# A change to a kernel

A Trainium2 kernel in raw Bass. Each change is traced through the code before it is run; then its result is given, and at the end why.

## The inputs

From the reference program:

~~~python
kernel_name = 'mk_adj_resnorm_d2_adj_r2_87d675'
~~~

The reference program's inputs, by name, type and shape:

~~~text
x: float32 [8, 1024, 128]
adj: int32 [1024, 1024]
L0_gnn_Wq: float32 [128, 128]
L0_gnn_bq: float32 [128]
L0_gnn_Wk: float32 [128, 128]
L0_gnn_bk: float32 [128]
L0_gnn_Wv: float32 [128, 128]
L0_gnn_bv: float32 [128]
L0_gnn_Wo: float32 [128, 128]
L0_gnn_bo: float32 [128]
L0_gnn_gamma: float32 [128]
L0_gnn_beta: float32 [128]
L1_gnn_W: float32 [128, 128]
L1_gnn_a: float32 [256, 1]
~~~

## The kernel

This version passes the check below. Lines that stand in the diff are not repeated here, as marked.

~~~python
import math
from contextlib import ExitStack
import numpy as np
import concourse.bass as bass
from concourse import mybir
F32 = mybir.dt.float32
F32R = mybir.dt.float32r
BF16 = mybir.dt.bfloat16
U8 = mybir.dt.uint8
I32 = mybir.dt.int32
ALU = mybir.AluOpType
ACT = mybir.ActivationFunctionType
AX = mybir.AxisListType
P = 128
HEADS = 4
SCORE_CLIP = 10.0
NEG_SLOPE = 0.2
LN_EPS = 1e-5
NEG_BIG = -1e30
def build(nc, x, adj, Wq, bq, Wk, bk, Wv, bv, Wo, bo, gamma, beta, W1, a1, out):
    B, N, F = x.shape
    assert F == P and N % P == 0
    NT = N // P
    DH = F // HEADS
    HALF = 512
    NH = N // HALF
    Q = 4
    NQ = N // Q
    assert NT * Q == DH and NT == 8
    SCALE = 1.0 / math.sqrt(DH)
# ... lines 31 to 36 stand in the diff
        def sb(name, shape, dt=F32):
            return ctx.enter_context(nc.sbuf_tensor(name, shape, dt))
        def sem(name):
            return ctx.enter_context(nc.semaphore(name))
        ident = sb("ident", [P, P])
        ident_bf = sb("ident_bf", [P, P], BF16)
        ones32 = sb("ones32", [P, DH])
        one_hot = sb("one_hot", [P, 2 * DH - 1])
        sel = sb("sel", [P, NT * Q, P], BF16)
        quad_first = sb("quad_first", [P, 1])
        w_nat = sb("w_nat", [P, 5, F])
        w_t = sb("w_t", [P, 5, F])
        bias_col = sb("bias_col", [P, 2])
        rows = sb("rows", [P, 4, F])
        a_sb = sb("a_sb", [P, 2])
        wa = sb("wa", [P, 2])
        eps_col = sb("eps_col", [P, 1])
        clip_t = sb("clip_t", [P, NT, N])
        keep_t = sb("keep_t", [P, NT, N], U8)
        bias_n = sb("bias_n", [P, NT, N], BF16)
        x_sb = sb("x_sb", [P, NT, F])
        xT = sb("xT", [P, N])
        k_st = sb("k_st", [P, HEADS, N], F32R)
        q_st = sb("q_st", [P, HEADS, N], F32R)
        v_sb = sb("v_sb", [P, NT, F])
        e_sb = sb("e_sb", [P, E_SLOTS, N])
        p_sb = sb("p_sb", [P, P_SLOTS, N])
        u_sb = sb("u_sb", [P, NT, N])
        r_sb = sb("r_sb", [P, NQ])
        r_rest = sb("r_rest", [P, 2, NQ])
        r_part = sb("r_part", [P, 3, NQ], BF16)
        x1 = sb("x1", [P, NT, F])
        stats = sb("stats", [P, NT, 6])
        halves = sb("halves", [P, 4, NT])
# ... lines 71 to 77 stand in the diff
        u_cols = sb("u_cols", [P, 2, NT])
        d_slope = sb("d_slope", [P, NT])
        m_tmp = sb("m_tmp", [P, NT])
        den = sb("den", [P, NT])
        q_hi = u_sb[:, 0, :].bitcast(F32R)
        q_lo = u_sb[:, 1, :].bitcast(F32R)
        k_hi = u_sb[:, 2, :].bitcast(F32R)
        k_lo = u_sb[:, 3, :].bitcast(F32R)
        adj_bf = [p_sb[:, n, 0:N // 2].bitcast(BF16) for n in range(2)]
        x1T = u_sb[:, 4, :]
        wh = u_sb[:, 5, :]
        ctxT = p_sb[:, 0, :]
# ... lines 90 to 102 stand in the diff
        ps_small = ctx.enter_context(nc.psum_tensor("ps_small", [P, HALF], F32))
        w_loaded = sem("w_loaded")
        adj_loaded = sem("adj_loaded")
        memsets = sem("memsets")
        consts = sem("consts")
        adj_cmp = sem("adj_cmp")
        adj_ps = sem("adj_ps")
        adj_used = sem("adj_used")
        wT_ps = sem("wT_ps")
        wT_ready = sem("wT_ready")
        wa_ps = sem("wa_ps")
        wa_ready = sem("wa_ready")
        x_loaded = sem("x_loaded")
        xT_ps = sem("xT_ps")
        xT_ready = sem("xT_ready")
        q_ps = sem("q_ps")
        k_ps = sem("k_ps")
        v_ps = sem("v_ps")
        hi_ready = sem("hi_ready")
        lo_ready = sem("lo_ready")
        v_ready = sem("v_ready")
        stacked = sem("stacked")
        scores_ready = sem("scores_ready")
        exp_ready = sem("exp_ready")
        probs_ready = sem("probs_ready")
        u_ready = sem("u_ready")
        u_saved = sem("u_saved")
        sums_done = sem("sums_done")
# ... lines 131 to 137 stand in the diff
        rstd_ready = sem("rstd_ready")
        act_chain = sem("act_chain")
        dve_chain = sem("dve_chain")
        x1_ready = sem("x1_ready")
        x1T_ps = sem("x1T_ps")
        x1T_ready = sem("x1T_ready")
        wh_ps = sem("wh_ps")
        drow_ps = sem("drow_ps")
        sd_ps = sem("sd_ps")
        sd_ready = sem("sd_ready")
        wh_ready = sem("wh_ready")
        m_ready = sem("m_ready")
        mrow_ps = sem("mrow_ps")
        slope_ready = sem("slope_ready")
        shifted = sem("shifted")
        exp1_ready = sem("exp1_ready")
        probs1_ready = sem("probs1_ready")
        h_ps = sem("h_ps")
        hT_ready = sem("hT_ready")
        den_ready = sem("den_ready")
        hp_ps = sem("hp_ps")
        neg_ready = sem("neg_ready")
# ... lines 160 to 166 stand in the diff
            sp.dma_start(u_sb[:].bitcast(I32), adj.rearrange("(t p) c -> p t c", p=P)
                         ).then_inc(adj_loaded, 16)
            for n, w in enumerate((Wq, Wk, Wv, Wo, W1)):
                sp.dma_start(w_nat[:, n, :], w).then_inc(w_loaded, 16)
            for n, b in enumerate((bq, bk)):
                sp.dma_start(bias_col[:, n:n + 1], b.rearrange("(p o) -> p o", o=1)).then_inc(w_loaded, 16)
# ... lines 173 to 182 stand in the diff
                        sp.wait_ge(done, i * 2 + n + 1)
                        for quad in range(4):
                            if low[quad] == part:
                                for h in range(HEADS):
# ... lines 187 to 203 stand in the diff
            pool.memset(ident_bf[:], 0.0).then_inc(memsets, 1)
            pool.memset(sel[:], 0.0).then_inc(memsets, 1)
            pool.memset(quad_first[:], 0.0).then_inc(memsets, 1)
            pool.memset(one_hot[:], 0.0).then_inc(memsets, 1)
            pool.memset(ones32[:], 1.0).then_inc(consts, 1)
            pool.memset(eps_col[:], LN_EPS).then_inc(consts, 1)
            pool.wait_ge(memsets, 5)
            pool.memset(one_hot[:, DH - 1:DH], 1.0).then_inc(consts, 1)
            for m in (ident, ident_bf):
                pool.affine_select(out=m[:], in_=m[:], compare_op=ALU.not_equal, fill=1.0, base=0,
                                   pattern=[[-1, P]], channel_multiplier=1).then_inc(consts, 1)
            sel_v = sel[:].rearrange("p k (h d) -> p k h d", h=HEADS)
            pool.affine_select(out=sel_v, in_=sel_v, compare_op=ALU.not_equal, fill=1.0, base=0,
                               pattern=[[-1, NT * Q], [-DH, HEADS], [0, DH]], channel_multiplier=1
                               ).then_inc(consts, 1)
# ... lines 219 to 231 stand in the diff
        def _(act):
            act.preload_act_table_set("natural_log_exp_and_others")
            act.wait_ge(wT_ps, 1)
            act.activation(w_t[:, 0:4, :].rearrange("p a f -> p (a f)"), ps_u[:, 0:4 * F], ACT.Copy
                           ).then_inc(wT_ready, 1)
            act.activation(w_t[:, 4, :], ps_u[:, 4 * F:5 * F], ACT.Copy).then_inc(wT_ready, 1)
            def rstd_of(i, k):
                act.wait_ge(var_ready, i * 3 + k + 1)
# ... lines 240 to 257 stand in the diff
                    for h in range(HEADS):
                        g = j * HEADS + h
                        act.wait_ge(scores_ready, i * NT * HEADS + g + 1)
                        if g >= E_SLOTS:
# ... lines 262 to 275 stand in the diff
                def exp1(t):
                    act.wait_ge(shifted, i * NT + t + 1)
                    act.activation(e_sb[:, t % E_SLOTS, :], e_sb[:, t % E_SLOTS, :], ACT.Exp
                                   ).then_inc(exp1_ready, 1)
                for t in range(NT):
                    if t >= E_SLOTS:
                        act.wait_ge(probs1_ready, i * NT + t - E_SLOTS + 1)
                    act.activation(e_sb[:, t % E_SLOTS, :], ps[0][:], ACT.Identity,
                                   bias=d_slope[:, t:t + 1]).then_inc(slope_ready, 1)
                    if t:
                        exp1(t - 1)
                exp1(NT - 1)
                act.wait_ge(h_ps, i + 1)
                act.wait_ge(probs1_ready, i * NT + NT)
                act.activation(hT, ps_u[:], ACT.Copy).then_inc(hT_ready, 1)
# ... lines 291 to 302 stand in the diff
            for t in range(NT):
                pe.wait_ge(adj_cmp, 3 * t + 2)
                if t:
                    pe.wait_ge(adj_used, 2 * t)
                for m in range(2):
                    dst = ps[m][:].bitcast(BF16)
                    for c in range(NT):
                        mm = pe.transpose(dst[:, c * P:(c + 1) * P], adj_bf[m][:, c * P:(c + 1) * P],
# ... lines 311 to 322 stand in the diff
                pe.wait_ge(xT_ready, i + 1)
                for n, (dst, done) in enumerate(((ps[1], q_ps), (ps[0], k_ps))):
                    for half in range(NH):
# ... lines 326 to 335 stand in the diff
                        pe.wait_ge(lo_ready, i * 2 + 2)
                        pe.wait_ge(stacked, i * STACKS * 16 + STACKS * 16)
                    else:
                        pe.wait_ge(exp_ready, i * NT * HEADS + g - 1)
                    for half in range(NH):
                        s = slice(half * HALF, (half + 1) * HALF)
                        mm = pe.matmul(ps[g % 2][:, s], k_st[:, h, j * P:(j + 1) * P], q_st[:, h, s],
                                       start=True, stop=True)
                    mm.then_inc(scores_ready, 1)
                def probs(j, h):
                    return p_sb[:, (j * HEADS + h) % P_SLOTS, :]
                def times_v(j, half):
                    if half == 0:
                        pe.wait_ge(probs_ready, i * NT * HEADS + (j + 1) * HEADS)
                    if j:
                        pe.wait_ge(u_saved, i * NT * NH + (j - 1) * NH + half + 1)
                    else:
                        pe.wait_ge(v_ready, i + 1)
                    s = slice(half * HALF, (half + 1) * HALF)
                    for h in range(HEADS):
                        d = slice(h * DH, (h + 1) * DH)
                        mm = pe.matmul(ps_u[d, s], v_sb[:, j, d], probs(j, h)[:, s], start=True, stop=True)
                    mm.then_inc(u_ready, 1)
                def sums(j, quarters):
                    for c in quarters:
                        k = j * Q + c
                        for h in range(HEADS):
                            mm = pe.matmul(ps_sum[h * DH:(h + 1) * DH, 0:NQ],
                                           one_hot[:, DH - 1 - k:2 * DH - 1 - k],
                                           probs(j, h)[:, c * NQ:(c + 1) * NQ],
                                           start=(k == 0), stop=(k == NT * Q - 1),
# ... lines 367 to 379 stand in the diff
                    if j >= 2:
                        pe.wait_ge(u_scaled, i * NT + j - 1)
                    for c in range(Q):
                        for n in range(3):
# ... lines 384 to 400 stand in the diff
                                   start=True, stop=True)
                mm.then_inc(drow_ps, 1)
                for t in range(NT):
                    mm = pe.matmul(ps_small[:, 2 * t:2 * t + 2], x1T[:, t * P:(t + 1) * P], wa[:],
                                   start=True, stop=True)
                mm.then_inc(sd_ps, 1)
                for t in range(NT):
# ... lines 408 to 413 stand in the diff
                    for t in range(NT):
                        mm = pe.matmul(dst[:, t * P:(t + 1) * P],
# ... lines 416 to 421 stand in the diff
                        s = slice(half * HALF, (half + 1) * HALF)
                        pe.matmul(ps_u[:, s], wh[:, t * P:(t + 1) * P], p_sb[:, t, s],
                                  start=(t == 0), stop=(t == NT - 1), skip_group_check=True)
                    if t % 4 == 3:
                        for half in range(NH):
                            s = slice(half * HALF, (half + 1) * HALF)
                            for c in range(4):
                                mm = pe.matmul((ps_sum, ps_small)[half][c * DH:(c + 1) * DH, :], ones32[:],
                                               p_sb[:, t - 3 + c, s], start=(t == 3),
                                               stop=(t == NT - 1), skip_group_check=True)
                mm.then_inc(h_ps, 1)
                pe.wait_ge(hT_ready, i + 1)
                pe.wait_ge(den_ready, i * 2 + 2)
                for t in range(NT):
                    pe.matmul(ps[0][:, t:t + 1], den_sb[:, t * P:(t + 1) * P], quad_first[:],
                              start=True, stop=True)
# ... lines 438 to 445 stand in the diff
            dve.wait_ge(adj_loaded, 16)
            for t in range(NT):
                a_t = u_sb[:, t, :].bitcast(I32)
                if t:
                    dve.wait_ge(adj_ps, 2 * t)
                    dve.wait_ge(adj_cmp, 3 * t)
                dve.tensor_scalar(adj_bf[0], a_t, 0.0, None, ALU.not_equal).then_inc(adj_cmp, 1)
                dve.tensor_scalar(adj_bf[1], a_t, 0.0, None, ALU.is_gt).then_inc(adj_cmp, 1)
                dve.wait_ge(adj_cmp, 3 * t + 2)
                dve.tensor_scalar(bias_n[:, t, :], adj_bf[1], -1.0, -NEG_BIG, ALU.add, ALU.mult
                                  ).then_inc(adj_cmp, 1)
                dve.wait_ge(adj_ps, 2 * (t + 1))
                q = slice(t * P, (t + 1) * P)
                for m, dst, a, b, op1 in ((0, clip_t, HI, LO, ALU.max), (1, keep_t, 255.0, 0.0, ALU.add)):
                    dve.tensor_scalar(dst[:, :, q],
                                      ps[m][:].bitcast(BF16)[:, 0:N].rearrange("p (c q) -> p c q", q=P),
# ... lines 462 to 468 stand in the diff
                    ins.then_inc(dve_chain, 1)
# ... lines 470 to 476 stand in the diff
                    dve.tensor_tensor(halves[:, 0, :], stats[:, :, 1], stats[:, :, 4], ALU.add)
                    dve.tensor_tensor(halves[:, 2, :], stats[:, :, 2], stats[:, :, 5], ALU.add)
                    chain(dve.tensor_tensor(halves[:, 1, :], stats[:, :, 1], stats[:, :, 4], ALU.subtract))
                    dve.tensor_scalar(mean[:], halves[:, 0, :], 0.5, None, ALU.mult)
                    chain(dve.tensor_tensor(halves[:, 3, :], halves[:, 1, :], halves[:, 1, :], ALU.mult))
# ... lines 482 to 502 stand in the diff
                    for h in range(HEADS):
                        g = j * HEADS + h
                        dve.wait_ge(exp_ready, i * NT * HEADS + g + 1)
                        dve.scalar_tensor_tensor(out=p_sb[:, g % P_SLOTS, :], in0=e_sb[:, g % E_SLOTS, :],
                                                 scalar=LO, in1=clip_t[:, j, :], op0=ALU.max,
                                                 op1=ALU.min).then_inc(probs_ready, 1)
                dve.wait_ge(sums_done, i * NT + NT)
                chain(dve.reciprocal(r_sb[:], ps_sum[:, 0:NQ]))
                chain(dve.tensor_copy(r_part[:, 0, :], r_sb[:]))
                chain(dve.tensor_tensor(r_rest[:, 0, :], r_sb[:], r_part[:, 0, :], ALU.subtract))
                chain(dve.tensor_copy(r_part[:, 1, :], r_rest[:, 0, :]))
# ... lines 514 to 539 stand in the diff
                                ).then_inc(sd_ready, 1)
                for t in range(NT):
                    ins = dve.tensor_tensor_reduce(p_sb[:, t, :], ps[0][:], bias_n[:, t, :], 1.0, NEG_BIG,
                                                   ALU.add, ALU.max, row_max[:, t:t + 1])
                chain(ins)
                dve.wait_ge(sd_ready, i + 1)
                chain(dve.tensor_tensor(m_tmp[:], row_max[:], sd_col[:, :, 0], ALU.add))
                dve.tensor_scalar(d_slope[:], sd_col[:, :, 1], NEG_SLOPE, None, ALU.mult)
                chain(dve.scalar_tensor_tensor(out=m_col[:], in0=m_tmp[:], scalar=NEG_SLOPE, in1=m_tmp[:],
                                               op0=ALU.mult, op1=ALU.max))
# ... lines 550 to 555 stand in the diff
                    dve.tensor_tensor(p_sb[:, t, :], e_sb[:, t % E_SLOTS, :], keep_t[:, t, :], ALU.min
                                      ).then_inc(probs1_ready, 1)
                for t in range(NT):
                    dve.wait_ge(slope_ready, i * NT + t + 1)
                    dve.scalar_tensor_tensor(out=e_sb[:, t % E_SLOTS, :], in0=ps[1][:],
                                             scalar=sd_col[:, t, 1:2], in1=e_sb[:, t % E_SLOTS, :],
                                             op0=ALU.add, op1=ALU.max).then_inc(shifted, 1)
                    if t:
                        mask1(t - 1)
                mask1(NT - 1)
                dve.wait_ge(h_ps, i + 1)
                dve.tensor_copy(den_sb[:, 0:HALF], ps_sum[:]).then_inc(den_ready, 1)
                dve.tensor_copy(den_sb[:, HALF:N], ps_small[:]).then_inc(den_ready, 1)
                dve.wait_ge(hp_ps, i + 1)
                chain(dve.reciprocal(den[:], ps[0][:, 0:NT]))
# ... lines 571 to 584 stand in the diff
    import numpy as _np
    import concourse.bacc as _bacc
    from concourse import mybir as _mybir
    from concourse.bass_utils import run_bass_kernel_spmd as _run
    nc = _bacc.Bacc("TRN2", target_bir_lowering=False, num_devices=1)
    arrays, args = {}, []
    for name in _INS:
        a = _np.ascontiguousarray(inputs[name])
        arrays[f"in_{name}"] = a
        args.append(nc.dram_tensor(f"in_{name}", a.shape, _mybir.dt.from_np(a.dtype),
                                   kind="ExternalInput").ap())
    shape = tuple(inputs["x"].shape)
    args.append(nc.dram_tensor("out_dram", shape, _mybir.dt.from_np(_np.dtype("float32")),
                               kind="ExternalOutput").ap())
    build(nc, *args)
    r = _run(nc, [arrays], core_ids=[0])
    return r.results[0]["out_dram"]
~~~

## The check

Each version is built for the chip and then run in the instruction-level simulator with its race detector on. The run must end, and the outputs must be finite and agree with the reference within bounds. A version can fail by a data race, a semaphore race, a deadlock, NaN or inf, wrong values, a read of memory that it has not written, or a refusal by the build. The simulator fills memory that was never written with NaN and refuses most reads of bytes that still belong to an earlier tile. The race detector takes semaphore waits and drains, with what follows from them, as order. Queue order serves between TensorE's matmuls and transposes, except in the row-tile case below; on another engine it does not order a compute instruction's write after an earlier compute instruction's read, whatever the distance. It also counts as data races, when nothing orders them, two engines on one PSUM bank and 32-partition quadrant, reads included; two matmuls from different row tiles of one tiling mode into one bank and quadrant; and two Pool instructions in which different Q7 cores both read or both write the same 16 partitions, the cores being counted from each operand's start partition. A wait on an engine's compute instruction covers its earlier compute instructions. Most reads of SBUF or PSUM bytes last written under another tensor's name are refused, padding included.

## Change 1, to the kernel above

~~~diff
--- before.py
+++ after.py
@@ -31,6 +31,7 @@
     LO = float(np.exp(np.float32(-SCORE_CLIP)))
     HI = float(np.exp(np.float32(SCORE_CLIP)))
     E_SLOTS = 3
+    LAG = 1
     P_SLOTS = 2 * HEADS
     STACKS = 8 * HEADS
     with ExitStack() as ctx:
@@ -71,7 +72,7 @@
         mean = sb("mean", [P, NT])
         f_var = sb("f_var", [P, NT])
         ln_var = sb("ln_var", [P, NT])
-        rstd = sb("rstd", [P, NT])
+        rstd_col = sb("rstd_col", [P, NT])
         sd_col = sb("sd_col", [P, NT, 2])
         row_max = sb("row_max", [P, NT])
         m_col = sb("m_col", [P, NT])
@@ -90,13 +91,15 @@
         y0 = p_sb[:, 1, :]
         xb = p_sb[:, 2, :]
         z0 = p_sb[:, 3, :]
+        x_beta = p_sb[:, 4, :]
+        g0 = p_sb[:, 5, :]
         hT = e_sb[:, 0, :]
         den_sb = e_sb[:, 1, :]
         h1 = p_sb[:, 0, :]
         h_neg = p_sb[:, 1, :]
         h_exp = p_sb[:, 2, :]
         z1 = p_sb[:, 3, :]
-        out_sb = p_sb[:, 7, :]
+        out_sb = u_sb[:, 5, :]
         ps = [ctx.enter_context(nc.psum_tensor(f"ps{n}", [P, N], F32)) for n in range(2)]
         ps_u = ctx.enter_context(nc.psum_tensor("ps_u", [P, N], F32))
         ps_sum = ctx.enter_context(nc.psum_tensor("ps_sum", [P, HALF], F32))
@@ -131,7 +134,7 @@
         r_split = sem("r_split")
         r_ps = sem("r_ps")
         u_scaled = sem("u_scaled")
-        ctx_ready = sem("ctx_ready")
+        added = sem("added")
         o_ps = sem("o_ps")
         xb_ready = sem("xb_ready")
         var_ready = sem("var_ready")
@@ -160,7 +163,7 @@
         elu_exp = sem("elu_exp")
         out_ready = sem("out_ready")
         out_stored = sem("out_stored")
-        DVE_CHAIN = 33
+        DVE_CHAIN = 24
         block = ctx.enter_context(nc.Block())
         @block.sync
         def _(sp):
@@ -173,10 +176,10 @@
             for n, b in enumerate((bv, bo, gamma, beta)):
                 sp.dma_start(rows[:, n, :], b.rearrange("(o f) -> o f", o=1).broadcast_to([P, F])
                              ).then_inc(w_loaded, 16)
-            for n in range(2):
-                sp.dma_start(a_sb[:, n:n + 1], a1[n * P:(n + 1) * P, :]).then_inc(w_loaded, 16)
+            sp.dma_start(a_sb[:, 0:1], a1[0:P, :]).then_inc(w_loaded, 16)
+            sp.dma_start(a_sb[:, 1:2], a1[P:2 * P, :]).then_inc(out_stored, 16)
             sp.dma_start(x_sb[:], x[0].rearrange("(t p) f -> p t f", p=P)).then_inc(x_loaded, 16)
-            def batch(i, last):
+            def stack(i):
                 for n, (hi, lo, st, low) in enumerate(((q_hi, q_lo, q_st, (0, 1, 0, 1)),
                                                        (k_hi, k_lo, k_st, (0, 0, 1, 1)))):
                     for part, src, done in ((0, hi, hi_ready), (1, lo, lo_ready)):
@@ -187,17 +190,20 @@
                                     sp.dma_start(st[quad * DH:(quad + 1) * DH, h, :].bitcast(F32),
                                                  src[h * DH:(h + 1) * DH, :].bitcast(F32)
                                                  ).then_inc(stacked, 16)
-                if not last:
-                    sp.wait_ge(x1_ready, i + 1)
+            def batch(i, last):
+                if not last:
+                    sp.wait_ge(xb_ready, i * 2 + 2)
                     sp.dma_start(x_sb[:], x[bass.ds(i + 1, 1)].rearrange("a (t p) f -> p (a t) f", p=P)
                                  ).then_inc(x_loaded, 16)
+                    stack(i + 1)
                 sp.wait_ge(out_ready, i + 1)
                 sp.dma_start(out[bass.ds(i, 1)].rearrange("a (t p) f -> p (a t) f", p=P),
                              out_sb.rearrange("p (t f) -> p t f", f=F)).then_inc(out_stored, 16)
+            stack(0)
             with sp.Fori(0, B - 1) as i:
                 batch(i, False)
             batch(B - 1, True)
-            sp.wait_ge(out_stored, 16 * B)
+            sp.wait_ge(out_stored, 16 * B + 16)
         @block.gpsimd
         def _(pool):
             pool.memset(ident[:], 0.0).then_inc(memsets, 1)
@@ -219,13 +225,14 @@
             for h in range(HEADS):
                 pool.wait_ge(consts, 6 + h)
                 pool.memset(quad_first[h * DH:h * DH + 1, :], 1.0).then_inc(consts, 1)
-            pool.wait_ge(w_loaded, 13 * 16)
+            pool.wait_ge(w_loaded, 12 * 16)
             def batch(i):
                 pool.wait_ge(x_loaded, i * 16 + 16)
                 pool.wait_ge(sums_done, i * NT + NT)
-                pool.tensor_tensor(xb.rearrange("p (t f) -> p t f", f=F), x_sb[:],
-                                   rows[:, 1:2, :].broadcast_to([P, NT, F]), ALU.add
-                                   ).then_inc(xb_ready, 1)
+                for dst, row in ((xb, 1), (x_beta, 3)):
+                    pool.tensor_tensor(dst.rearrange("p (t f) -> p t f", f=F), x_sb[:],
+                                       rows[:, row:row + 1, :].broadcast_to([P, NT, F]), ALU.add
+                                       ).then_inc(xb_ready, 1)
             with pool.Fori(0, B) as i:
                 batch(i)
         @block.scalar
@@ -240,18 +247,21 @@
                 act.activation(ln_var[:], f_var[:], ACT.Ln, bias=eps_col[:], scale=1.0 / F
                                ).then_inc(act_chain, 1)
                 act.wait_ge(act_chain, i * 3 + k + 1)
-                act.activation(rstd[:], ln_var[:], ACT.Exp, scale=-0.5).then_inc(rstd_ready, 1)
-            def batch(i):
+                act.activation(rstd_col[:], ln_var[:], ACT.Exp, scale=-0.5).then_inc(rstd_ready, 1)
+            def save_xT(i):
                 act.wait_ge(xT_ps, i + 1)
                 act.activation(xT[:], ps[0][:], ACT.Copy).then_inc(xT_ready, 1)
+            def high_parts(i):
                 act.wait_ge(q_ps, i + 1)
                 act.activation(q_hi, ps[1][:], ACT.Identity, bias=bias_col[:, 0:1]).then_inc(hi_ready, 1)
                 act.wait_ge(k_ps, i + 1)
                 act.activation(k_hi, ps[0][:], ACT.Identity, bias=bias_col[:, 1:2]).then_inc(hi_ready, 1)
+            def batch(i, last):
                 def save_u(j, half):
                     act.wait_ge(u_ready, i * NT * NH + j * NH + half + 1)
-                    if j < 4 and half == 0:
+                    if j == 0 and half == 0:
                         act.wait_ge(stacked, i * STACKS * 16 + STACKS * 16)
+                        act.wait_ge(out_stored, i * 16 + 16)
                     act.activation(u_sb[:, j, half * HALF:(half + 1) * HALF],
                                    ps_u[:, half * HALF:(half + 1) * HALF], ACT.Copy).then_inc(u_saved, 1)
                 for j in range(NT):
@@ -262,14 +272,18 @@
                             act.wait_ge(probs_ready, i * NT * HEADS + g - E_SLOTS + 1)
                         act.activation(e_sb[:, g % E_SLOTS, :], ps[g % 2][:], ACT.Exp, scale=SCALE
                                        ).then_inc(exp_ready, 1)
-                        if j and h in (1, 2):
-                            save_u(j - 1, h - 1)
+                        if j and h >= 2:
+                            save_u(j - 1, h - 2)
                 save_u(NT - 1, 0)
                 save_u(NT - 1, 1)
+                if not last:
+                    save_xT(i + 1)
                 rstd_of(i, 0)
+                if not last:
+                    high_parts(i + 1)
                 rstd_of(i, 1)
                 act.wait_ge(x1T_ps, i + 1)
-                act.activation(x1T, ps[0][:], ACT.Copy).then_inc(x1T_ready, 1)
+                act.activation(x1T, ps_u[:], ACT.Copy).then_inc(x1T_ready, 1)
                 act.wait_ge(wh_ps, i + 1)
                 act.activation(wh, ps[1][:], ACT.Copy).then_inc(wh_ready, 1)
                 act.wait_ge(mrow_ps, i * 2 + 1)
@@ -291,12 +305,15 @@
                 act.wait_ge(neg_ready, i + 1)
                 act.activation(h_exp, h_neg, ACT.Exp).then_inc(elu_exp, 1)
                 rstd_of(i, 2)
-            with act.Fori(0, B) as i:
-                batch(i)
+            save_xT(0)
+            high_parts(0)
+            with act.Fori(0, B - 1) as i:
+                batch(i, False)
+            batch(B - 1, True)
         @block.tensor
         def _(pe):
             pe.wait_ge(consts, 10)
-            pe.wait_ge(w_loaded, 13 * 16)
+            pe.wait_ge(w_loaded, 12 * 16)
             for n in range(5):
                 mm = pe.transpose(ps_u[:, n * F:(n + 1) * F], w_nat[:, n, :], ident[:])
             mm.then_inc(wT_ps, 1)
@@ -311,12 +328,12 @@
                                           ident_bf[:])
                     mm.then_inc(adj_ps, 1)
             pe.wait_ge(wT_ready, 2)
+            pe.wait_ge(out_stored, 16)
             pe.matmul(ps_small[:, 0:2], w_t[:, 4, :], a_sb[:], start=True, stop=True).then_inc(wa_ps, 1)
             pe.wait_ge(wa_ready, 1)
             pe.wait_ge(adj_used, 2 * NT)
-            def batch(i):
+            def queries_keys(i):
                 pe.wait_ge(x_loaded, i * 16 + 16)
-                pe.wait_ge(out_ready, i)
                 for t in range(NT):
                     mm = pe.transpose(ps[0][:, t * P:(t + 1) * P], x_sb[:, t, :], ident[:])
                 mm.then_inc(xT_ps, 1)
@@ -326,10 +343,12 @@
                         s = slice(half * HALF, (half + 1) * HALF)
                         mm = pe.matmul(dst[:, s], w_t[:, n, :], xT[:, s], start=True, stop=True)
                     mm.then_inc(done, 1)
+            def values(i):
                 for t in range(NT):
                     mm = pe.matmul(ps_u[:, t * P:(t + 1) * P], xT[:, t * P:(t + 1) * P], w_t[:, 2, :],
                                    start=True, stop=True)
                 mm.then_inc(v_ps, 1)
+            def batch(i, last):
                 def scores(j, h):
                     g = j * HEADS + h
                     if g < 2:
@@ -367,13 +386,14 @@
                                            skip_group_check=True)
                     if c == Q - 1:
                         mm.then_inc(sums_done, 1)
-                for j in range(NT + 1):
-                    for h in range(HEADS):
-                        if j < NT:
-                            scores(j, h)
-                        if j:
-                            (lambda: times_v(j - 1, 0), lambda: times_v(j - 1, 1),
-                             lambda: sums(j - 1, (0, 1)), lambda: sums(j - 1, (2, 3)))[h]()
+                for g in range(NT * HEADS + HEADS + LAG):
+                    if g < NT * HEADS:
+                        scores(g // HEADS, g % HEADS)
+                    j, piece = divmod(g - HEADS - LAG, HEADS)
+                    if j >= 0 and piece < 2:
+                        times_v(j, piece)
+                    elif j >= 0:
+                        sums(j, (2 * piece - 4, 2 * piece - 3))
                 pe.wait_ge(r_split, i + 1)
                 pe.wait_ge(exp_ready, (i + 1) * NT * HEADS)
                 for j in range(NT):
@@ -384,17 +404,21 @@
                             mm = pe.matmul(ps[j % 2][:, c * NQ:(c + 1) * NQ], sel[:, j * Q + c, :],
                                            r_part[:, n, :], start=(n == 0), stop=(n == 2))
                     mm.then_inc(r_ps, 1)
-                pe.wait_ge(ctx_ready, i + 1)
+                pe.wait_ge(added, (i + 1) * (NT - 1))
                 pe.wait_ge(u_saved, (i + 1) * NT * NH)
                 for t in range(NT):
                     mm = pe.matmul(ps_u[:, t * P:(t + 1) * P], ctxT[:, t * P:(t + 1) * P], w_t[:, 3, :],
                                    start=True, stop=True)
                 mm.then_inc(o_ps, 1)
+                if not last:
+                    queries_keys(i + 1)
                 pe.wait_ge(x1_ready, i + 1)
                 for t in range(NT):
-                    mm = pe.transpose(ps[0][:, t * P:(t + 1) * P], x1[:, t, :], ident[:])
+                    mm = pe.transpose(ps_u[:, t * P:(t + 1) * P], x1[:, t, :], ident[:])
                 mm.then_inc(x1T_ps, 1)
                 pe.wait_ge(x1T_ready, i + 1)
+                if not last:
+                    pe.wait_ge(lo_ready, i * 2 + 4)
                 for half in range(NH):
                     s = slice(half * HALF, (half + 1) * HALF)
                     mm = pe.matmul(ps[0][:, s], wa[:, 1:2].broadcast_to([P, P]), x1T[:, s],
@@ -408,6 +432,8 @@
                     mm = pe.matmul(ps[1][:, t * P:(t + 1) * P], x1T[:, t * P:(t + 1) * P], w_nat[:, 4, :],
                                    start=True, stop=True)
                 mm.then_inc(wh_ps, 1)
+                if not last:
+                    values(i + 1)
                 pe.wait_ge(m_ready, i + 1)
                 pe.wait_ge(wh_ready, i + 1)
                 for n, dst in ((1, ps[0]), (0, ps[1])):
@@ -416,6 +442,8 @@
                                        u_cols[:, n, t:t + 1].broadcast_to([P, P]),
                                        ident[:], start=True, stop=True)
                     mm.then_inc(mrow_ps, 1)
+                if not last:
+                    pe.wait_ge(v_ready, i + 2)
                 for t in range(NT):
                     pe.wait_ge(probs1_ready, i * NT + t + 1)
                     for half in range(NH):
@@ -438,8 +466,13 @@
                 for t in range(NT):
                     mm = pe.transpose(ps[1][:, t * P:(t + 1) * P], hT[:, t * P:(t + 1) * P], ident[:])
                 mm.then_inc(hp_ps, 1)
-            with pe.Fori(0, B) as i:
-                batch(i)
+                pe.wait_ge(neg_ready, i + 1)
+            queries_keys(0)
+            values(0)
+            pe.wait_ge(v_ready, 1)
+            with pe.Fori(0, B - 1) as i:
+                batch(i, False)
+            batch(B - 1, True)
         @block.vector
         def _(dve):
             dve.wait_ge(consts, 10)
@@ -462,7 +495,17 @@
                                       a, b, ALU.mult, op1).then_inc(adj_used, 1)
             dve.wait_ge(wa_ps, 1)
             dve.tensor_copy(wa[:], ps_small[:, 0:2]).then_inc(wa_ready, 1)
-            def batch(i):
+            def low_parts(i):
+                for n, (src, hi, lo) in enumerate(((ps[1], q_hi, q_lo), (ps[0], k_hi, k_lo))):
+                    dve.wait_ge(hi_ready, i * 2 + n + 1)
+                    dve.scalar_tensor_tensor(out=lo, in0=src[:], scalar=bias_col[:, n:n + 1],
+                                             in1=hi.bitcast(F32), op0=ALU.add, op1=ALU.subtract
+                                             ).then_inc(lo_ready, 1)
+            def values(i):
+                dve.wait_ge(v_ps, i + 1)
+                dve.tensor_tensor(v_sb[:], ps_u[:].rearrange("p (t f) -> p t f", f=F),
+                                  rows[:, 0:1, :].broadcast_to([P, NT, F]), ALU.add).then_inc(v_ready, 1)
+            def batch(i, last):
                 steps = [0]
                 def chain(ins):
                     steps[0] += 1
@@ -470,7 +513,7 @@
                     dve.wait_ge(dve_chain, i * DVE_CHAIN + steps[0])
                 def tiles(ap):
                     return ap.rearrange("p (t f) -> p t f", f=F)
-                def layernorm(src, dst, k, done):
+                def rstd(src, k):
                     for t in range(NT):
                         ins = dve.bn_stats(stats[:, t, :], src[:, t, :])
                     chain(ins)
@@ -482,21 +525,12 @@
                     dve.scalar_tensor_tensor(out=f_var[:], in0=halves[:, 3, :], scalar=F / 4,
                                              in1=halves[:, 2, :], op0=ALU.mult, op1=ALU.add
                                              ).then_inc(var_ready, 1)
+                def normalise(src, dst, k):
                     dve.wait_ge(rstd_ready, i * 3 + k + 1)
                     for t in range(NT):
                         ins = dve.tensor_scalar(dst[:, t, :], src[:, t, :], mean[:, t:t + 1],
-                                                rstd[:, t:t + 1], ALU.subtract, ALU.mult)
-                    done(ins)
-                for n, (src, hi, lo, ready) in enumerate(((ps[1], q_hi, q_lo, None),
-                                                          (ps[0], k_hi, k_lo, None))):
-                    dve.wait_ge(hi_ready, i * 2 + n + 1)
-                    dve.scalar_tensor_tensor(out=lo, in0=src[:], scalar=bias_col[:, n:n + 1],
-                                             in1=hi.bitcast(F32), op0=ALU.add, op1=ALU.subtract
-                                             ).then_inc(lo_ready, 1)
-                dve.wait_ge(v_ps, i + 1)
-                dve.tensor_tensor(v_sb[:], tiles(ps_u[:]), rows[:, 0:1, :].broadcast_to([P, NT, F]),
-                                  ALU.add).then_inc(v_ready, 1)
-                dve.wait_ge(out_stored, i * 16)
+                                                rstd_col[:, t:t + 1], ALU.subtract, ALU.mult)
+                    return ins
                 for j in range(NT):
                     if j >= 2:
                         dve.wait_ge(sums_done, i * NT + j - 1)
@@ -514,26 +548,35 @@
                 chain(dve.tensor_tensor(r_rest[:, 1, :], r_rest[:, 0, :], r_part[:, 1, :], ALU.subtract))
                 dve.tensor_copy(r_part[:, 2, :], r_rest[:, 1, :]).then_inc(r_split, 1)
                 dve.wait_ge(u_saved, (i + 1) * NT * NH)
-                for j in range(NT):
-                    dve.wait_ge(r_ps, i * NT + j + 1)
-                    dst = ctxT if j == 0 else u_sb[:, j, :]
-                    dve.tensor_tensor(dst, u_sb[:, j, :], ps[j % 2][:], ALU.mult).then_inc(u_scaled, 1)
-                    if j:
-                        dve.wait_ge(u_scaled, i * NT + j + 1)
-                        ins = dve.tensor_tensor(ctxT, ctxT, u_sb[:, j, :], ALU.add)
-                        if j < NT - 1:
-                            chain(ins)
-                ins.then_inc(ctx_ready, 1)
+                for j in range(NT + 1):
+                    if j < NT:
+                        dve.wait_ge(r_ps, i * NT + j + 1)
+                        dst = ctxT if j == 0 else u_sb[:, j, :]
+                        dve.tensor_tensor(dst, u_sb[:, j, :], ps[j % 2][:], ALU.mult).then_inc(u_scaled, 1)
+                    if j >= 2:
+                        dve.wait_ge(u_scaled, i * NT + j)
+                        if j > 2:
+                            dve.wait_ge(added, i * (NT - 1) + j - 2)
+                        dve.tensor_tensor(ctxT, ctxT, u_sb[:, j - 1, :], ALU.add).then_inc(added, 1)
                 dve.wait_ge(o_ps, i + 1)
-                dve.wait_ge(xb_ready, i + 1)
+                dve.wait_ge(xb_ready, i * 2 + 2)
                 chain(dve.tensor_tensor(y0, ps_u[:], xb, ALU.add))
-                layernorm(tiles(y0), tiles(z0), 0, chain)
-                chain(dve.tensor_tensor(tiles(y0), tiles(z0), rows[:, 2:3, :].broadcast_to([P, NT, F]),
-                                        ALU.mult))
-                chain(dve.tensor_tensor(tiles(z0), tiles(y0), rows[:, 3:4, :].broadcast_to([P, NT, F]),
-                                        ALU.add))
-                chain(dve.tensor_tensor(tiles(y0), tiles(z0), x_sb[:], ALU.add))
-                layernorm(tiles(y0), x1, 1, lambda ins: ins.then_inc(x1_ready, 1))
+                rstd(tiles(y0), 0)
+                for t in range(NT):
+                    ins = dve.scalar_tensor_tensor(out=tiles(g0)[:, t, :], in0=tiles(y0)[:, t, :],
+                                                   scalar=mean[:, t:t + 1], in1=rows[:, 2, :],
+                                                   op0=ALU.subtract, op1=ALU.mult)
+                chain(ins)
+                dve.wait_ge(rstd_ready, i * 3 + 1)
+                for t in range(NT):
+                    ins = dve.scalar_tensor_tensor(out=tiles(z0)[:, t, :], in0=tiles(g0)[:, t, :],
+                                                   scalar=rstd_col[:, t:t + 1], in1=tiles(x_beta)[:, t, :],
+                                                   op0=ALU.mult, op1=ALU.add)
+                chain(ins)
+                rstd(tiles(z0), 1)
+                normalise(tiles(z0), x1, 1).then_inc(x1_ready, 1)
+                if not last:
+                    low_parts(i + 1)
                 dve.wait_ge(drow_ps, i + 1)
                 dve.wait_ge(sd_ps, i + 1)
                 dve.tensor_copy(sd_col[:].rearrange("p t c -> p (t c)"), ps_small[:, 0:2 * NT]
@@ -550,6 +593,8 @@
                 dve.tensor_tensor(u_cols[:, 0, :], sd_col[:, :, 0], m_col[:], ALU.subtract)
                 dve.scalar_tensor_tensor(out=u_cols[:, 1, :], in0=sd_col[:, :, 0], scalar=NEG_SLOPE,
                                          in1=m_col[:], op0=ALU.mult, op1=ALU.subtract).then_inc(m_ready, 1)
+                if not last:
+                    values(i + 1)
                 dve.wait_ge(mrow_ps, i * 2 + 2)
                 def mask1(t):
                     dve.wait_ge(exp1_ready, i * NT + t + 1)
@@ -571,14 +616,20 @@
                 chain(dve.tensor_tensor(tiles(h1), tiles(ps[1][:]),
                                         den[:].unsqueeze(2).broadcast_to([P, NT, F]), ALU.mult))
                 dve.tensor_scalar(h_neg, h1, 0.0, None, ALU.min).then_inc(neg_ready, 1)
-                chain(dve.tensor_scalar(z1, h1, 0.0, -1.0, ALU.max, ALU.add))
-                chain(dve.tensor_tensor(tiles(z1), tiles(z1), x1[:], ALU.add))
+                chain(dve.scalar_tensor_tensor(out=tiles(z1), in0=tiles(h1), scalar=0.0, in1=x1[:],
+                                               op0=ALU.max, op1=ALU.add))
                 dve.wait_ge(elu_exp, i + 1)
-                chain(dve.tensor_tensor(h1, z1, h_exp, ALU.add))
-                layernorm(tiles(h1), tiles(out_sb), 2, lambda ins: ins.then_inc(out_ready, 1))
+                chain(dve.scalar_tensor_tensor(out=h1, in0=h_exp, scalar=-1.0, in1=z1,
+                                               op0=ALU.add, op1=ALU.add))
+                rstd(tiles(h1), 2)
+                normalise(tiles(h1), tiles(out_sb), 2).then_inc(out_ready, 1)
+                dve.wait_ge(out_ready, i + 1)
                 assert steps[0] == DVE_CHAIN, steps
-            with dve.Fori(0, B) as i:
-                batch(i)
+            low_parts(0)
+            values(0)
+            with dve.Fori(0, B - 1) as i:
+                batch(i, False)
+            batch(B - 1, True)
 _INS = ["x", "adj", "L0_gnn_Wq", "L0_gnn_bq", "L0_gnn_Wk", "L0_gnn_bk", "L0_gnn_Wv", "L0_gnn_bv",
         "L0_gnn_Wo", "L0_gnn_bo", "L0_gnn_gamma", "L0_gnn_beta", "L1_gnn_W", "L1_gnn_a"]
 def kernel(**inputs):
~~~

### Trace

1. Hunks in order.
 - `LAG = 1`; buffer `rstd` becomes `rstd_col`.
 - New views `x_beta` (p_sb row 4) and `g0` (row 5); `out_sb` moves to u_sb row 5.
 - `ctx_ready` becomes `added`; `DVE_CHAIN` goes from 33 to 24.
 - SP: the second a1 half counts on `out_stored`; `stack` is split out and run one batch ahead; x reloads after `xb_ready`.
 - Pool: two adds per batch.
 - ACT: `save_xT` and `high_parts` for i+1 run inside batch i; `save_u` moves to h 2 and 3; x1T is read from `ps_u`.
 - PE: `queries_keys` and `values` for i+1 run inside batch i; lagged schedule; new waits on `lo_ready`, `v_ready`, `neg_ready`.
 - DVE: `low_parts` and `values` for i+1; pipelined context sum; refactored layernorm; shorter ELU.

2. Setup counts. `w_loaded` now has 5 weights, bq and bk, four rows and one a1 column: 12, matching `12 * 16`. The second column is covered by `pe.wait_ge(out_stored, 16)` before the wa matmul. Could an output store supply those 16? The first store needs `out_ready` 1, downstream of that matmul, so no. ACT's wait `i * 16 + 16` is 16 at i=0 and 32 at i=1, after store 0. The final count is 16 + 16B, as waited.

3. x_sb reuse. SP reloads at `xb_ready, i * 2 + 2`. Pool increments twice per batch, so both adds have read x_sb. The PE transposes of batch i precede `sums_done`, on which Pool waited. DVE no longer reads x_sb: `x_beta` replaces that read. Closed.

4. Pool destinations. Rows 2 and 4 of p_sb are written after `sums_done` reaches 8(i+1). The last probabilities, g=28..31, sit in slots 4..7, and `sums(7, (2, 3))` is their last reader, so slot 4 is free. DVE reads x_beta after `xb_ready, i * 2 + 2`. Its later overwrite, the reduce into `p_sb[:, t, :]`, follows the chained z0 loop. Both Pool operands start at partition 0, so each core keeps its own partitions.

5. Lagged PE schedule. g runs 0..36; `divmod(g - 5, 4)` is negative for g<5, first (0,0) at g=5, last (7,3) at g=36. Pieces 2 and 3 give quarters (0,1) and (2,3), so each j increments `sums_done` once.
 Can PE and ACT block each other? Take j=3: at g=13 PE issues scores 13, then `times_v(2, 0)`, which needs probs 12 (g≤11) and u_saved of (1,0), done by ACT after exp 10. ACT's `save_u(2, 0)` comes after exp 14, whose scores PE issues at slot 14, after slot 13's times_v. At slot 14 `times_v(2, 1)` needs save (1,1), done after exp 11. DVE's probabilities for j=3 need `sums_done` 2, from sums(1) at slot 12, and scores 12 need only exp 10. No cycle. At the tail g=33..36 run without scores, and ACT's two trailing save_u calls match.

6. Context sum. At j=0 and 1 DVE only scales. At j=2 it scales row 2, waits u_scaled 2 (rows 0 and 1), then adds row 1. For j=3..8 it also waits `added` 1..6. Seven increments per batch match PE's `(i + 1) * (NT - 1)`. PE at j=2 waits u_scaled 1 before reusing ps[0]; DVE has read it. The last add waited for scale 7, so PE may reuse both ps tensors afterwards.

7. Next batch's q and k in PSUM. After `o_ps`, PE transposes x into ps[0], whose scale reads are closed by step 6. The k matmul overwrites ps[0] only after `xT_ready`. DVE reads y0 from ps_u, untouched here. ACT `high_parts(i+1)` reads ps[1], then ps[0]; DVE `low_parts` waits for each matching `hi_ready`, so the two are never on one bank. The drow matmul into ps[0] waits `lo_ready, i * 2 + 4`, which is batch i+1's second low part. The x1 transposes enter ps_u after `x1_ready`, past the y0 read.

8. u_sb aliasing. `high_parts(i+1)` writes rows 0 and 2: has DVE finished scaling them? ACT is past `rstd_of(i, 0)`, whose `var_ready` follows every add. DVE writes rows 1 and 3 later on its own queue, past waited chains. Rows 4 and 5 (x1T, wh) do not meet the stack DMAs. The DMAs overwrite q_st and k_st after hi_ready, which follows q_ps and k_ps on PE, hence all scores of batch i. In batch i+1, `save_u(0, 0)` waits for all 32 stacks and output store i before any u_sb row is overwritten; a single wait at j=0 covers later saves in ACT program order.
 Output row 5: DVE writes it after `hp_ps`, so PE has finished with wh. The store read is closed by ACT's out_stored wait.

9. Next values and ps_u. `values(i+1)` is issued after x1T_ready, so ACT has read ps_u. DVE runs `values(i+1)` after issuing m_ready; PE reaches that matmul before waiting for m_ready, so no cycle. The h accumulation waits `v_ready, i + 2`, exactly that read. On the last batch x1T_ready is sufficient. v_sb's old readers precede v_ps on PE, and xT is not rewritten until batch i+1's own prefetch.

10. Removed start waits. PE no longer waits `out_ready, i`. Batch i+1's first scores write ps[0] and ps[1], last read by DVE for den and h1; h1 is chained before h_neg, whose `neg_ready` PE now waits for. DVE no longer waits for out_stored before writing p_sb, but out_sb has left p_sb. ACT's h_exp is covered by `elu_exp`, and `dve.wait_ge(out_ready, i + 1)` closes the final read of h1 and mean.

11. DVE chain count and small buffers: r 5, y0 1, rstd 3, g0 1, z0 1, rstd 3, row max and m 3, den and h1 2, z1 1, h1 1, rstd 3: 24. `mean` precedes the chained halves[3], so g0 may read it; it is rewritten only after the chained z0. f_var is rewritten after rstd_ready. rstd_col is rewritten by ACT after the next var_ready, past the z0 reads. The VectorE page says the DRAIN after every DVE op does not make a same-engine read-after-write safe; these chains are semaphore waits, one of the cures it names.

12. Arithmetic. z0 = (y0−mean)·gamma·rstd + (x+beta), with rows 2 and 3 being gamma and beta: the old value regrouped. The ELU gives max(h,0)+x1, then exp−1 added: the same value. Scalars are `[P,1]` columns or immediates and the shapes agree, [P,128], [P,8,128] or [P,1024], all starting at partition 0.

13. Cross-engine cycle over a batch. ACT's `high_parts(i+1)` lies between rstd 0 and rstd 1; PE supplies q and k after o_ps using only x_loaded and xT_ready, both already attainable. SP holds the output store until after stack(i+1), whose last need is DVE's low_parts, before out_ready. Progress holds.

14. Weighing. The riskiest new access is the early overwrite of u_sb rows 0..3 with the next batch's q and k; `rstd_of(i, 0)` behind `var_ready` closes it, and the stacked wait closes the return direction. Hidden lines are mostly unaltered context. No fault was met; the forecast is a pass.

Verdict before the run: it passes the check (chance of passing: 87 in 100).

### Result

The version passed the check.

## Why change 1 passed

A near version failed with a data race:

~~~text
RaceCondition: Single-core race (core 0)
WRITE(p_sb) without proper synchronization with prior op READ(p_sb) which is DVE instruction #213, but this WRITE is only synchronized with DVE instructions through #212.
Prior Instruction I-2700 : DVE TensorScalarPtr wait:S[rstd_ready]>=R[DVE_tmp_2697] out=[dt.float32@u_sb_set+5120:[[8192, 128], [1, 128]]] in=[dt.float32@p_sb_set:[[8192, 128], [1, 128]], dt.float32@mean_set:[[8, 128], [1, 1]], dt.float32@rstd_col_set:[[8, 128], [1, 1]]] op0=AluOpType.subtract reverse0=False op1=AluOpType.mult reverse1=False apply_transpose=False is_tensor_scalar_addr=False is_scalar_tensor_tensor=False is_tensor_tensor_scan=False negate_second_output=False 
[cut]
~~~

From that version to this one:

~~~diff
--- before.py
+++ after.py
@@ -624,4 +624,5 @@
                 rstd(tiles(h1), 2)
                 normalise(tiles(h1), tiles(out_sb), 2).then_inc(out_ready, 1)
+                dve.wait_ge(out_ready, i + 1)
                 assert steps[0] == DVE_CHAIN, steps
             low_parts(0)
~~~

The easiest place to break was the turn from one batch to the next on DVE. The last `normalise(tiles(h1), tiles(out_sb), 2)` reads `h1`, which is `p_sb[:, 0, :]`. The next batch's first probability write goes to `p_sb[:, g % P_SLOTS, :]` with g = 0, the same row, on the same engine. Before the change, `dve.wait_ge(out_stored, i * 16)` at the batch start covered those reads, because each store follows `out_ready`. PE's `pe.wait_ge(out_ready, i)` covered them too, by way of the scores and `exp_ready`. The change removes both waits and puts `dve.wait_ge(out_ready, i + 1)` at the batch end.

The near version lacks exactly that line. Its message names the earlier READ(p_sb): a subtract and multiply of p_sb at offset 0 with mean and rstd_col into u_sb at 5120, which is row 5 (5 × 1024), so tile t = 0 of that normalise. The WRITE was synchronised only through #212, one short of #213. The writer is cut off; likely it is the slot 0 probability write.

The deciding rule comes from the check's text: queue order on another engine than TensorE does not order a compute instruction's write after an earlier compute instruction's read, whatever the distance. The VectorE page measures a same-engine read after write, not this direction, so the harm on a chip is open.

The trace in hindsight. Step 10 decided it: it saw that the out_stored wait was gone and named `dve.wait_ge(out_ready, i + 1)` as closing "the final read of h1 and mean". The near run confirms that this line is needed. Step 14 instead ranked the u_sb rows as riskiest; its closing order there stands in the code.

Step 5 has one false count: "At the tail g=33..36 run without scores". The loop runs g = 0..36 and scores only for g < 32, so five slots, 32..36, have none; slot 32 is `sums(6, (2, 3))`. The conclusion is unaffected.

The recount of 24 chain steps in step 11 holds. The pass settles the open deadlock and aliasing doubts for the simulator only.

To carry over. When a removed wait on a store also ordered a DVE engine's last reads before its next batch's writes to the same buffer, check that another wait covers those reads, since this checker does not take DVE queue order for it.
